# A change to a kernel

A Trainium2 kernel in raw Bass. Each change is traced through the code before it is run; then its result is given, and at the end why.

## The inputs

From the reference program:

~~~python
kernel_name = 'mk_decoder_preln_d1_seqx_r4_4fdc66'
~~~

The reference program's inputs, by name, type and shape:

~~~text
x: float32 [16, 256, 256]
ctx_1024: float32 [16, 77, 256]
L0_attn_W: float32 [256, 768]
L0_xattn_Wq: float32 [256, 256]
L0_xattn_bq: float32 [256]
L0_xattn_Wk: float32 [256, 256]
L0_xattn_bk: float32 [256]
L0_xattn_Wv: float32 [256, 256]
L0_xattn_bv: float32 [256]
L0_ffn_Wfc_s: float32 [256, 1024]
L0_ffn_bfc_s: float32 [1024]
L0_ffn_Wproj_s: float32 [1024, 256]
L0_ffn_bproj_s: float32 [256]
L0_ffn_Wr: float32 [256, 8]
L0_ffn_Wfc: float32 [8, 256, 1024]
L0_ffn_bfc: float32 [8, 1024]
L0_ffn_Wproj: float32 [8, 1024, 256]
L0_ffn_bproj: float32 [8, 256]
~~~

## The kernel

This version passes the check below. Parts that the changes do not touch are left out, as marked.

~~~python
import math
from contextlib import ExitStack
import concourse.bass as bass
from concourse import mybir
F32 = mybir.dt.float32
F16 = mybir.dt.float16
I32 = mybir.dt.int32
U32 = mybir.dt.uint32
ALU = mybir.AluOpType
ACT = mybir.ActivationFunctionType
AX = mybir.AxisListType
ds = bass.ds
P = 128
LN_EPS = 1e-5
ATTN_EPS = 1e-6
W_SCALE = 256.0
A_SCALE = 16.0
UNSCALE = 1.0 / (W_SCALE * A_SCALE)
LAG = 4
CONVERT_FROM, CONVERT_EVERY = 32, 6
TOP_SLOT, GATE_SLOT, COUNT_SLOT, PLACE_SLOT = 10, 18, 21, 23
SLOTS = 4
def decoder_layer(nc, x, ctx_in, attn_w, wq_in, bq_in, wk_in, bk_in, wv_in, bv_in,
                  fc_s, bfc_s, proj_s, bproj_s, wr_in, fc, bfc, proj, bproj, out):
    B, S, D = x.shape
    CK = ctx_in.shape[1]
    E, _, H = fc.shape
    T = B * S
    TB = S // P
    TILES = T // P
    DK = D // P
    FC = H // P
    BLK = S
    NSH = T // BLK
    FULL = (2 * T - E * (BLK - 1) + BLK - 1) // BLK
    HALF = 2 * T // P + E - 1 - FULL * TB
    NRT = FULL + HALF
    NBLK = NSH + NRT
    ROW_TILES = FULL * TB + HALF
    ROW = D + E + 1
    HALVES = 2 * (E + 1)
    SCALE = float(D) ** -0.5 / (A_SCALE * A_SCALE)
    assert 2 * E == NSH
    PADS = 3
    SEND_FROM, SEND_BLOCKS = 5, 10
    PAD_STEPS = (ROW_TILES + PADS * TB - 1) // (PADS * TB)
    assert FULL == 25 and HALF == 21 and PAD_STEPS < B
    assert S == 256 and D == 256 and H == 1024 and CK <= P
    rows_dram = nc.dram_tensor("rows_by_expert", [PAD_STEPS * PADS * TB * P, ROW], F32).ap()
    rows16_dram = rows_dram.bitcast(F16)[:, 0:2 * D]
    x2_dram = nc.dram_tensor("x2_residual", [T, D], F32).ap()
    def tiles_in(n):
        return TB if n < FULL else 1
    def rows_of(n):
        first = n * BLK if n < FULL else FULL * BLK + (n - FULL) * P
        return slice(first, first + tiles_in(n) * P)
    def sent(n):
        return sum(tiles_in(m) for m in range(n)) * 16
    def tiles_of(ap, b):
        return ap.rearrange("(b t p) n -> b p t n", t=TB, p=P)[ds(b, 1)].rearrange("b p t n -> p (b t) n")
    out_rows = out.rearrange("b s d -> (b s) d")
    x_rows = x.rearrange("b s d -> (b s) d")
    with ExitStack() as stack:
        def sb(name, shape, dt):
            return stack.enter_context(nc.sbuf_tensor(name, shape, dt))
        def pb(name, shape, dt=F32):
            return stack.enter_context(nc.psum_tensor(name, shape, dt))
        def sem(name):
            return stack.enter_context(nc.semaphore(name))
        w1 = sb("w1_parts", [P, HALVES * 2048], F16)
        w2 = sb("w2_parts", [P, HALVES * 2048], F16)
        rows = sb("rows", [P, TILES, ROW], F32)
        rows16 = rows[:, :, :].bitcast(F16)
        rows_i = rows[:, :, :].bitcast(I32)
        stage1 = sb("stage_w1", [P, 1024], F32)
        stage2 = sb("stage_w2", [P, 4, 256], F32)
# ... lines 77 to 99 left out
        MW = ROW - D
        FW = MW * TB + 512 + 1024 + 512 + 1024 + 1024 + 256
        fbuf = sb("expert_buffers", [P, FW], F32)
        at = [0]
        def cut(n):
            at[0] += n
            return fbuf[:, at[0] - n:at[0]]
# ... lines 107 to 116 left out
        token = [sb(f"token{i}", [P, TB], I32) for i in range(SLOTS)]
        def words(w, first, halves):
            return w[:, first * 2048:(first + halves) * 2048].bitcast(F32)
        store = w2[:, 8 * 2048:16 * 2048].rearrange("p (b t l k n) -> p b t l k n", b=B, t=TB, l=2, k=DK)
        regions = [[words(w1, 12, 4), 0, 4096], [words(w1, 4, 4), 0, 4096], [words(w2, 4, 4), 0, 4096],
                   [words(w2, 0, 4), 0, 4096], [words(w1, 0, 4), 0, 4096]]
        def lend(n, pattern=None, **dims):
            for r in regions:
                if r[2] - r[1] >= n:
                    r[1] += n
                    ap = r[0][:, r[1] - n:r[1]]
                    return ap.rearrange(pattern, **dims) if pattern else ap
            raise ValueError("no room")
# ... lines 130 to 154 left out
        prob = lend(TB * CK, "p (t n) -> p t n", t=TB)
        probT = lend(S)
        wr = lend(DK * E, "p (k n) -> p k n", k=DK)
        wr16 = lend(DK * E).bitcast(F16).rearrange("p (k l n) -> p k l n", k=DK, l=2)
        pad_row = lend(ROW)
        bias_rows = lend(P)
        wq = xn[1]
        wkT, wqT = halves32[1].rearrange("p (k n) -> p k n", k=DK), xn[2]
        key_bias = fold_cols[:, 0:DK]
        row_cols = fold_cols[:, DK:2 * DK]
        row_bias = fold_cols[:, 2 * DK:2 * DK + 1]
        flat_stage = [stage1[:, :], stage2[:, :, :].rearrange("p c n -> p (c n)")]
        scratch_words = words(w1, 8, 4)
        route = [[scratch_words, 0, 4096]]
        def scratch(n):
            route[0][1] += n
            assert route[0][1] <= route[0][2]
            return scratch_words[:, route[0][1] - n:route[0][1]]
        TE = TILES * E
        def te(ap):
            return ap.rearrange("p (t e) -> p t e", e=E)
        hot = [te(scratch(TE)) for _ in range(2)]
        gated = te(scratch(TE))
        picked = scratch(TE).bitcast(F16)[:, 0:TE]
        logits = te(scratch(TE))
# ... lines 180 to 226 left out
        sc_ps = bank7[:, 0:TB * CK].rearrange("p (t n) -> p t n", t=TB)
        pT_ps = bank7[:, 0:S]
        pv_ps = bank0[:, :].rearrange("p (t n) -> p t n", t=TB)
        lg_ps = bank6[:, 0:TILES * E].rearrange("p (t n) -> p t n", t=TILES)
        wT_ps = [bank7[:, :].rearrange("p (k n) -> p k n", k=DK), bank6[:, :].rearrange("p (k n) -> p k n", k=DK)]
        fold_ps = bank7[:, :].rearrange("p (k n) -> p k n", k=DK)
        cols_ps = bank6[:, 0:2 * DK + 1]
        biasT_ps = bank0[:, 0:NB1 + 2 * DK]
        count_ps = bank6[:, :].rearrange("p (j n) -> p j n", j=2)
        hid = [bank_st[:, 0, :], bank_st[:, 1, :], bank3[:, :], bank7[:, :]]
        ysum = [bank_kv[:, c, :].rearrange("p (t n) -> p t n", t=TB) for c in range(2)]
        s = {}
        for name in ("proj_loaded0 proj_loaded1 proj_hi proj_lo const_loaded x_loaded ctx_loaded w1_loaded w2_loaded "
                     "x2_stored pads_stored ones_set ident_set pow_set biasT_done bias_ready sixteen_set wr_hi wr_ready "
                     "sums_step stats_step var_ready rstd_ready xn1_ready xn2_ready xn3_ready "
                     "hi1_ready hi2_ready hi3_ready lo1_ready lo2_ready lo3_ready turned1 turned2 turned3 "
                     "shift_ready kv_done q_done expk_ready v_copied expq_ready reluk_ready reluq_ready kfeat_ready qfeat_ready "
                     "state_done state_copied attn_done z_step x1_ready "
                     "wkT_done wqT_done wkT_copied wqT_copied fold_done cols_done fold_hi wv_hi cols_hi fold_ready "
                     "ctxT_done ctxT_hi ctxT_lo k2v2_done key_hi key_ready v2_ready "
                     "scores_done smax_step smax_ready p_ready rinv_ready pT_done pT_copied pv_done x2_ready "
                     "logits_done top_step below_set w1_hi w2_hi w1_lo w2_lo "
                     "route_step route_iota exp_gate counts_done picked_ready routed rows_sent "
                     "up_done gelu_done g_hi g_hi_act g_ready down_done y_read y_ready "
                     "meta_taken carried meta_loaded xT_loaded0 xT_loaded1 xh_loaded0 xh_loaded1 xh_loaded2 xh_loaded3 x2blk_loaded b2_loaded "
# ... lines 252 to 254 left out
        def live(b):
            return not isinstance(b, int) or 0 <= b < B
        def got(eng, name, b):
            eng.wait_ge(s[name], b + 1)
        def got_if(eng, name, b):
            if isinstance(b, int):
                b = min(b, B - 1)
                if b < 0:
                    return
            eng.wait_ge(s[name], b + 1)
        def apart(eng):
            eng.wait_ge(s["ones_set"], 1)
        def steps(eng, step, first, end):
            for i in range(-2, first):
                step(i)
            with eng.Fori(first, end) as i:
                step(i)
            for i in range(end, B + LAG + 1):
                step(i)
        def half_of(i):
            return 2 * E + i if isinstance(i, int) and i in (0, 1) else None
        def stream(eng, body):
            body(0, 0, False, None)
            for G in range(1, NSH):
                body(G, G % 2, False, "shared")
            body(NSH, 0, True, "shared", slot=0, nth=1)
            for n in range(1, NRT):
                body(NSH + n, n % 2, True, "routed", slot=n % SLOTS, nth=n // 2 + 1)
        def width(G):
            return P * tiles_in(G - NSH)
        FIRST_HALF = NSH + FULL
        LAG_FULL, LAG_HALF = 2, 6
        LAST = B - 1
        def split_by_act(c):
            return c < FC * NSH and (c < CONVERT_FROM or c % 2 == 1)
        def act_splits(c):
            return sum(split_by_act(k) for k in range(min(c + 1, FC * NSH)))
        def converting(c, at):
            half = (c - at - CONVERT_FROM) // CONVERT_EVERY
            if (c - at - CONVERT_FROM) % CONVERT_EVERY == 0 and 0 <= half < NSH:
                return half
            return None
        def fetches(G):
            return FIRST_HALF - HALF <= G < FIRST_HALF
        def is_last(G):
            return isinstance(G, int) and G == NBLK - 1
        def next_kind(G, routed):
            if is_last(G):
                return None
            return "routed" if routed or (isinstance(G, int) and G == NSH - 1) else "shared"
        w1_half = fc.rearrange("e (k p) f -> (e k) p f", p=P)
        w2_half = proj.rearrange("e (h c p) n -> (e h) p c n", p=P, c=4)
        @block.sync
        def _(sp):
            def load(dst, src):
                sp.dma_start(dst, src).then_inc(s["const_loaded"], 16)
            sp.dma_start(rows[:, 0:TB, 0:D], tiles_of(x_rows, 0)).then_inc(s["x_loaded"], 16)
            for k in range(DK):
                rows_k = slice(k * P, (k + 1) * P)
                sp.dma_start(flat_stage[k][:, 0:3 * D], attn_w[rows_k, :]).then_inc(s[f"proj_loaded{k}"], 16)
            load(wq, wq_in.rearrange("(k p) n -> p k n", p=P))
            load(wk, wk_in.rearrange("(k p) n -> p k n", p=P))
            load(wv, wv_in.rearrange("(k p) n -> p k n", p=P))
            load(wr, wr_in.rearrange("(k p) n -> p k n", p=P))
            load(bias_rows[0:E * FC, :], bfc.rearrange("e (c p) -> (e c) p", p=P))
            load(bias_rows[E * FC:NB1, :], bfc_s.rearrange("(c p) -> c p", p=P))
            load(bias_rows[NB1:NB1 + DK, :], bq_in.rearrange("(k p) -> k p", p=P))
            load(bias_rows[NB1 + DK:NB1 + 2 * DK, :], bk_in.rearrange("(k p) -> k p", p=P))
            load(bv, bv_in.rearrange("(a n) -> a n", a=1).broadcast_to([P, D]))
            w1_shared = fc_s.rearrange("(k p) f -> k p f", p=P)
            w2_shared = proj_s.rearrange("(h c p) n -> h p c n", p=P, c=4)
            def load_half(half, before):
                shared = isinstance(half, int) and half >= 2 * E
                a = w1_shared[half - 2 * E] if shared else w1_half[ds(half, 1)].rearrange("a p f -> p (a f)")
                c = w2_shared[half - 2 * E] if shared else w2_half[ds(half, 1)].rearrange("a p c n -> p (a c) n")
                sp.wait_ge(s["w1_lo"], before)
                sp.dma_start(stage1[:, :], a).then_inc(s["w1_loaded"], 16)
                sp.wait_ge(s["w2_lo"], before)
                sp.dma_start(stage2[:, :, :], c).then_inc(s["w2_loaded"], 16)
            def turn_norm(n, b):
                got(sp, f"lo{n + 1}_ready", b)
                got_if(sp, "q_done" if n == 0 else "scores_done", b - 1)
                sp.dma_start_transpose(xnT[n].rearrange("p t l k n -> p (t l k) n"),
                                       halves16[n].rearrange("p t l n -> p (t l n)")).then_inc(s[f"turned{n + 1}"], 16)
            def load_x(b):
                if 1 <= b < B:
                    sp.wait_ge(s["x_loaded"], b * 16)
                    sp.dma_start(rows[:, ds(b * TB, TB), 0:D], tiles_of(x_rows, b)).then_inc(s["x_loaded"], 16)
            def turn_third(b):
                got(sp, "lo3_ready", b)
                got_if(sp, "logits_done", b - 1)
                for tt in range(TB):
                    sp.dma_start_transpose(store[:, ds(b, 1), tt].rearrange("p b l k n -> p (b l k) n"),
                                           rows16[:, ds(b * TB + tt, 1), 0:2 * D].rearrange("p a n -> p (a n)"))\
                        .then_inc(s["turned3"], 16)
            def store_x2(b):
                got(sp, "x2_ready", b)
                sp.wait_ge(s["x2_stored"], b * 16)
                sp.dma_start(tiles_of(x2_dram, b), rows[:, ds(b * TB, TB), 0:D]).then_inc(s["x2_stored"], 16)
            def step(i):
                if isinstance(i, int) and i == 0:
                    sp.wait_ge(s["proj_lo"], 1)
                if (half := half_of(i)) is not None:
                    load_half(half, half - 2 * E)
                if i > 0:
                    load_x(i + 3)
# ... lines 361 to 364 left out
                if live(i - 1):
                    b = i - 1
                    sp.wait_ge(s["ctxT_done"], b)
                    sp.dma_start(ctx_sb[0:CK, :], ctx_in[ds(b, 1)].rearrange("b s d -> s (b d)"))\
                        .then_inc(s["ctx_loaded"], 16)
                if live(i - 3):
                    store_x2(i - 3)
# ... lines 372 to 382 left out
            for i in range(-2, LAST + 3):
                step(i)
            load_half(0, 2)
            turn_third(LAST - 1)
            store_x2(LAST)
            def load_b2(G, e):
                sp.wait_ge(s["y_read"], G)
                src = bproj_s.rearrange("(a n) -> a n", a=1) if isinstance(e, int) else bproj[ds(e, 1)]
                sp.dma_start(b2blk, src.broadcast_to([P, D])).then_inc(s["b2_loaded"], 16)
            def finish_shared(G, parity):
                got(sp, "y_ready", G)
                sp.dma_start(tiles_of(out_rows, G), ybuf[parity]).then_inc(s[f"y_stored{parity}"], 16)
            def shared_block(G, parity):
                if isinstance(G, int) and G == 0:
                    sp.wait_ge(s["x2_stored"], B * 16)
                else:
                    sp.wait_ge(s["y_ready"], G)
                sp.dma_start(x2blk, tiles_of(x2_dram, G)).then_inc(s["x2blk_loaded"], 16)
                load_b2(G, E)
                if not (isinstance(G, int) and G == 0):
                    finish_shared(G - 1, 1 - parity)
            shared_block(0, 0)
            turn_third(LAST)
            sp.wait_ge(s["logits_done"], B)
            sp.wait_ge(s["pads_stored"], PAD_STEPS * 16)
            for c in range(FC, FC * NSH - 2):
                if (half := converting(c, -1)) is not None and half > 0:
                    load_half(half, half + 2)
                if c % FC == 3 and c < FC * (NSH - 1):
                    shared_block(c // FC, c // FC % 2)
            sp.wait_ge(s["rows_sent"], 2 * TILES * 16)
            def load_rows(n):
                sp.wait_ge(s["meta_taken"], n)
                sp.dma_start(meta[:, 0:tiles_in(n), :],
                             rows_dram[rows_of(n), D:ROW].rearrange("(t p) w -> p t w", p=P)).then_inc(s["meta_loaded"], 16)
            def load_xT(n):
                if n >= 2:
                    sp.wait_ge(s["up_done"], FC * (NSH + n - (1 if n < FULL + 2 else 3)))
                if n < FULL:
                    sp.dma_start_transpose(xT[n % 2].rearrange("p l k n -> p (l k) n"),
                                           rows16_dram[rows_of(n), :]).then_inc(s[f"xT_loaded{n % 2}"], 16)
                else:
                    m = (n - FULL) % 4
                    sp.dma_start_transpose(xT_half[m].rearrange("p l k n -> p (l k) n"),
                                           rows16_dram[rows_of(n), :]).then_inc(s[f"xh_loaded{m}"], 16)
            def expert_of(n):
                return sp.value_load(blk_expert[0:1, ds(n, 1)], min_val=0, max_val=E - 1)
# ... lines 430 to 447 left out
        def _(pool):
# ... lines 449 to 460 left out
            def convert_lo(half, before):
                pool.wait_ge(s["w1_hi"], before + 1)
                pool.tensor_tensor(w1[:, ds(half * 2048 + 1024, 1024)], stage1[:, :], w1[:, ds(half * 2048, 1024)],
                                   ALU.subtract).then_inc(s["w1_lo"], 1)
            def step(i):
                if (half := half_of(i)) is not None:
                    convert_lo(half, half - 2 * E)
                if not isinstance(i, int) or i < B + LAG - 1:
                    pool.wait_ge(s["var_ready"], i + 3)
                    pool.tensor_tensor(rstd[:, :], var_eps[:, :], minus_half[:, :], ALU.pow)\
                        .then_inc(s["rstd_ready"], 1)
# ... lines 472 to 513 left out
        def _(act):
            def copy(dst, src, name):
                act.activation(dst, src, ACT.Copy).then_inc(s[name], 1)
            def convert_w1(half, before):
                act.wait_ge(s["w1_loaded"], (before + 1) * 16)
                act.activation(w1[:, ds(half * 2048, 1024)], stage1[:, :], ACT.Copy, scale=W_SCALE)
                act.activation(stage1[:, :], stage1[:, :], ACT.Copy, scale=W_SCALE).then_inc(s["w1_hi"], 1)
            def convert_w2(half, before):
                act.wait_ge(s["w2_loaded"], (before + 1) * 16)
                act.activation(w2[:, ds(half * 2048, 1024)], flat_stage[1], ACT.Copy, scale=W_SCALE)\
                    .then_inc(s["w2_hi"], 1)
            def high(n, b):
                got(act, f"xn{n + 1}_ready", b)
                if not (isinstance(b, int) and b == 0):
                    act.wait_ge(s[f"turned{n + 1}"], 16 * b)
                act.activation(halves16[n][:, :, 0, :], xn[n], ACT.Copy, scale=A_SCALE).then_inc(s[f"hi{n + 1}_ready"], 1)
            def norm_first(b):
                act.wait_ge(s["shift_ready"], b)
                got(act, "lo1_ready", b - 1)
                for t in range(TB):
                    op = act.activation(xn[0][:, t, :], rows[:, b * TB + t, 0:D], ACT.Identity,
                                        bias=shift[:, t:t + 1], scale=rstd[:, t:t + 1])
                op.then_inc(s["xn1_ready"], 1)
            def exp_scores(b):
                got(act, "smax_ready", b)
                got_if(act, "pT_done", b - 1)
                for tt in range(TB):
                    op = act.activation(prob[:, tt, :], sc_ps[:, tt, :], ACT.Exp, bias=nbias[:, tt:tt + 1],
                                        scale=SCALE, accum_out=psum_p[:, tt:tt + 1])
                op.then_inc(s["p_ready"], 1)
            def high_third(b):
                got(act, "xn3_ready", b)
                act.wait_ge(s["x2_stored"], (b + 1) * 16)
                act.activation(rows16[:, ds(b * TB, TB), 0:D], xn[2], ACT.Copy, scale=A_SCALE)\
                    .then_inc(s["hi3_ready"], 1)
            def copy_prob(b):
                got(act, "pT_done", b)
                got_if(act, "pv_done", b - 1)
                copy(probT[0:CK, :], pT_ps[0:CK, :], "pT_copied")
# ... lines 553 to 609 left out
                    act.activation(fold_cols, cols_ps, ACT.Copy, scale=A_SCALE).then_inc(s["cols_hi"], 1)
                    act.wait_ge(s["cols_hi"], 1)
            high(0, 0)
            for k in range(DK):
                act.wait_ge(s[f"proj_loaded{k}"], 16)
                act.activation(proj16[:, k, 0, :], flat_stage[k][:, 0:3 * D], ACT.Copy, scale=W_SCALE)\
                    .then_inc(s["proj_hi"], 1)
            for i in range(-2, LAST + 3):
                step(i)
            exp_scores(LAST)
            high_third(LAST - 1)
            copy_prob(LAST)
            def convert_last(half, w, stage, loaded, done):
                act.wait_ge(s[loaded], (HALVES - 2 * E + half + 1) * 16)
                act.activation(w[:, half * 2048:half * 2048 + 1024], stage, ACT.Copy, scale=W_SCALE).then_inc(s[done], 1)
            bias_expert = {}
            def body(G, parity, routed, before, at_start=False, slot=0, prior=None, nth=None):
                def expert_of(n):
                    return act.value_load(blk_expert[0:1, ds(n, 1)], min_val=0, max_val=E - 1)
                e = E
                if routed:
                    e = bias_expert[G] if G in bias_expert else expert_of(G - NSH)
                for f in range(FC):
                    if f == 4 and fetches(G):
                        bias_expert[G + HALF] = expert_of(G + HALF - NSH)
                    got(act, "up_done", FC * G + f)
                    c = FC * G + f
                    at = slice(0, width(G))
                    spare = g32[f % 2]
                    if G >= FIRST_HALF:
                        pair = (c - FC * FIRST_HALF) // 2
                        spare = g32[pair % 2]
                        at = slice(f % 2 * P, f % 2 * P + P)
                        if f % 2 == 0:
                            act.wait_ge(s["g_ready"], FC * FIRST_HALF + pair - 1 if pair < 2 else c - 2)
                    elif c >= 2:
                        act.wait_ge(s["g_ready"], c - 1)
                    bias = bias_cols[:, ds(e * FC + f, 1)]
                    act.activation(spare[:, at], hid[c % 4][:, 0:width(G)], ACT.Gelu_apprx_tanh, bias=bias,
                                   scale=UNSCALE).then_inc(s["gelu_done"], 1)
                    if split_by_act(c):
                        if c >= 4:
                            act.wait_ge(s["down_done"], c - 3)
                        got(act, "gelu_done", c)
                        act.activation(gs[f % 4][:, 0, :], spare[:, :], ACT.Copy, scale=A_SCALE)\
                            .then_inc(s["g_hi_act"], 1)
                    if (half := converting(c, 2)) is not None:
                        convert_last(half, w1, stage1[:, :], "w1_loaded", "w1_hi")
                    if (half := converting(c, 4)) is not None:
                        convert_last(half, w2, flat_stage[1], "w2_loaded", "w2_hi")
                    if c == 2:
                        high_third(LAST)
            stream(act, body)
        @block.vector
        def _(dve):
            route_count = [0]
            top_count = [0]
            def chain(op, name, count, own=False):
                op.then_inc(s[name], 1)
                if own:
                    apart(dve)
                dve.wait_ge(s[name], count)
            def layer_norm(n, b):
                got_if(dve, f"hi{n + 1}_ready", b - 1)
                if n == 1 and isinstance(b, int) and b == 0:
                    dve.wait_ge(s["cols_done"], 1)
                for t in range(TB):
                    r = rows[:, ds(b * TB + t, 1), 0:D].rearrange("p a n -> p (a n)")
                    op = dve.tensor_scalar(xn[n][:, t, :], r, mv[:, n, t, 0:1],
                                           rstd[:, n * TB + t:n * TB + t + 1], ALU.subtract, ALU.mult)
                op.then_inc(s[f"xn{n + 1}_ready"], 1)
            def low(n, b):
                got(dve, f"hi{n + 1}_ready", b)
                dve.scalar_tensor_tensor(halves16[n][:, :, 1, :], xn[n], A_SCALE, halves16[n][:, :, 0, :],
                                         ALU.mult, ALU.subtract).then_inc(s[f"lo{n + 1}_ready"], 1)
            def split_w2(half, before):
                dve.wait_ge(s["w2_hi"], before + 1)
                dve.scalar_tensor_tensor(w2[:, ds(half * 2048 + 1024, 1024)], flat_stage[1], W_SCALE,
                                         w2[:, ds(half * 2048, 1024)], ALU.mult, ALU.subtract).then_inc(s["w2_lo"], 1)
            def top_two(part):
                of = [top[:, j, :].rearrange("p (t a) -> p t a", a=1).broadcast_to([P, TILES, E]) for j in range(2)]
                at_e = place_at.rearrange("p (t a) -> p t a", a=1).broadcast_to([P, TILES, E])
                below = below_e[:, :].rearrange("p (a e) -> p a e", a=1).broadcast_to([P, TILES, E])
                if part == 0:
                    got(dve, "logits_done", LAST)
                    dve.wait_ge(s["below_set"], 1)
                    count_top(dve.tensor_copy(below_e, below_i))
                    count_top(dve.tensor_scalar(logits, lg_ps, UNSCALE, None, ALU.mult))
                elif part == 1:
                    count_top(dve.tensor_reduce(top[:, 0, :], logits, AX.X, ALU.max))
                    count_top(dve.tensor_tensor(chosen, logits, of[0], ALU.is_equal))
                elif part == 2:
                    count_top(dve.tensor_tensor(chosen, chosen, below, ALU.mult))
                    count_top(dve.tensor_reduce(place_at, chosen, AX.X, ALU.min))
                elif part == 3:
                    count_top(dve.tensor_tensor(hot[0], below, at_e, ALU.is_equal))
                    count_top(dve.scalar_tensor_tensor(logits, hot[0], -3.0e38, logits, ALU.mult, ALU.add))
                elif part == 4:
                    count_top(dve.tensor_reduce(top[:, 1, :], logits, AX.X, ALU.max))
                    count_top(dve.tensor_tensor(chosen, logits, of[1], ALU.is_equal))
                elif part == 5:
                    count_top(dve.tensor_tensor(chosen, chosen, below, ALU.mult))
                    count_top(dve.tensor_reduce(place_at, chosen, AX.X, ALU.min))
                elif part == 6:
                    count_top(dve.tensor_tensor(hot[1], below, at_e, ALU.is_equal))
                    then(dve.tensor_tensor(dlog, top[:, 1, :], top[:, 0, :], ALU.subtract))
                else:
                    dve.wait_ge(s["route_iota"], 5)
                    then(dve.tensor_copy(iota_blk, iota_blk_i))
                    dve.tensor_tensor(picked.rearrange("p (t e) -> p t e", e=E), hot[0], hot[1], ALU.add)\
                        .then_inc(s["picked_ready"], 1)
            def count_top(op):
                top_count[0] += 1
                chain(op, "top_step", top_count[0])
            def sums(i, n, b, last):
                apart(dve)
                if n == 0:
                    dve.wait_ge(s["x_loaded"], (b + 1) * 16)
                else:
                    got(dve, "x1_ready" if n == 1 else "x2_ready", b)
                for tt in range(TB):
                    op = dve.bn_stats(stats[:, n, tt, :], rows[:, b * TB + tt, 0:D])
                if last:
                    op.then_inc(s["sums_step"], 1)
            def score_max(b):
                got(dve, "scores_done", b)
                got_if(dve, "p_ready", b - 1)
                chain(dve.reduce_max(nmax[:, :], sc_ps, AX.X, negate=True), "smax_step", b + 1)
                dve.tensor_scalar(nbias[:, :], nmax[:, :], SCALE, None, ALU.mult).then_inc(s["smax_ready"], 1)
            def low_third(b):
                got(dve, "hi3_ready", b)
                dve.scalar_tensor_tensor(rows16[:, ds(b * TB, TB), D:2 * D], xn[2], A_SCALE,
                                         rows16[:, ds(b * TB, TB), 0:D], ALU.mult, ALU.subtract)\
                    .then_inc(s["lo3_ready"], 1)
            def invert_sum(b):
                got(dve, "p_ready", b)
                dve.reciprocal(rinv[:, :], psum_p[:, :]).then_inc(s["rinv_ready"], 1)
            def add_context(b):
                got(dve, "rinv_ready", b)
                got(dve, "pv_done", b)
                for tt in range(TB):
                    r = rows[:, b * TB + tt, 0:D]
                    op = dve.scalar_tensor_tensor(r, pv_ps[:, tt, :], rinv[:, tt:tt + 1], r, ALU.mult, ALU.add)
                op.then_inc(s["x2_ready"], 1)
            def variances(i, sums_of):
                apart(dve)
                dve.wait_ge(s["sums_step"], i + 3)
                for n, b in sums_of:
                    for tt in range(TB):
                        op = dve.bn_aggr(mv[:, n, tt, :], stats[:, n, tt, :])
                chain(op, "stats_step", i + 3)
                dve.tensor_scalar(var_eps[:, :].rearrange("p (n t) -> p n t", n=3), mv[:, :, :, 1], LN_EPS, None,
                                  ALU.add).then_inc(s["var_ready"], 1)
            def step(i):
# ... lines 764 to 773 left out
                if i == -1:
                    layer_norm(0, 0)
                    low(0, 0)
                    for k in range(DK):
                        dve.wait_ge(s["proj_hi"], k + 1)
                        op = dve.scalar_tensor_tensor(proj16[:, k, 1, :], flat_stage[k][:, 0:3 * D], W_SCALE,
                                                      proj16[:, k, 0, :], ALU.mult, ALU.subtract)
                    op.then_inc(s["proj_lo"], 1)
                elif live(i + 1):
                    dve.scalar_tensor_tensor(shift[:, :], mv[:, 0, :, 0], -1.0, rstd[:, 0:TB], ALU.mult, ALU.mult)\
# ... lines 784 to 814 left out
                if live(i):
                    got(dve, "reluk_ready", i)
                    dve.scalar_tensor_tensor(kfeat, expk, 1.0, kfeat, ALU.min, ALU.add).then_inc(s["kfeat_ready"], 1)
                if live(i - 3):
                    add_context(i - 3)
# ... lines 820 to 831 left out
                if live(i):
                    got(dve, "reluq_ready", i)
                    dve.scalar_tensor_tensor(qfeatT, expq, 1.0, qfeatT, ALU.min, ALU.add).then_inc(s["qfeat_ready"], 1)
                if i == 1:
                    dve.wait_ge(s["fold_hi"], 1)
# ... lines 837 to 861 left out
            def then(op):
                route_count[0] += 1
                chain(op, "route_step", route_count[0])
            def over_e(ap):
                return ap.rearrange("p (t a) -> p t a", a=1).broadcast_to([P, TILES, E])
            def over_t(ap):
                return ap.rearrange("p (a e) -> p a e", a=1).broadcast_to([P, TILES, E])
            def route(part):
                if part == 0:
                    dve.wait_ge(s["exp_gate"], 1)
# ... lines 872 to 932 left out
                else:
# ... lines 934 to 938 left out
                    if part == 19:
                        dve.tensor_copy(dest[:, :, :], dest_f).then_inc(s["routed"], 1)
            def evacuate(G, parity, shared, prior=None):
                dve.wait_ge(s["down_done"], FC * (G + 1))
                dve.wait_ge(s["b2_loaded"], 16 * (G + 1))
                if not (isinstance(G, int) and G == 0):
                    if isinstance(G, int) and G in (NSH, NSH + 1):
                        dve.wait_ge(s[f"y_stored{parity}"], 16 * (NSH // 2))
                    elif shared:
                        if not (isinstance(G, int) and G < 2):
                            dve.wait_ge(s[f"y_stored{parity}"], 16 * prior)
                    else:
                        dve.wait_ge(s["y_added"], sent(G - (NSH + 1)))
                if G >= FIRST_HALF:
                    y = ybuf[parity][:, 0, :]
                    chain(dve.scalar_tensor_tensor(y, ysum[parity][:, 0, :], UNSCALE, b2blk, ALU.mult, ALU.add),
                          "y_part", G - FIRST_HALF + 1)
                    dve.scalar_tensor_tensor(y, ysum[parity][:, 1, :], UNSCALE, y, ALU.mult, ALU.add)\
                        .then_inc(s["y_read"], 1)
                    dve.wait_ge(s["y_read"], G + 1)
                    dve.tensor_scalar(y, y, gate[parity][:, 0:1], None, ALU.mult).then_inc(s["y_ready"], 1)
                    return
                for t in range(TB):
                    op = dve.scalar_tensor_tensor(ybuf[parity][:, t, :], ysum[parity][:, t, :], UNSCALE, b2blk,
                                                  ALU.mult, ALU.add)
                op.then_inc(s["y_read"], 1)
                dve.wait_ge(s["y_read"], G + 1)
                if shared:
                    dve.wait_ge(s["x2blk_loaded"], 16 * (G + 1))
                    dve.tensor_tensor(ybuf[parity], ybuf[parity], x2blk, ALU.add).then_inc(s["y_ready"], 1)
                else:
                    for t in range(TB):
                        op = dve.tensor_scalar(ybuf[parity][:, t, :], ybuf[parity][:, t, :], gate[parity][:, t:t + 1], None, ALU.mult)
                    op.then_inc(s["y_ready"], 1)
            def split_last(half, w, stage, ready, done, chunk):
                dve.wait_ge(s[ready], HALVES - 2 * E + half + 1)
                cols = slice(chunk * 512, chunk * 512 + 512)
                op = dve.scalar_tensor_tensor(w[:, half * 2048 + 1024:half * 2048 + 2048][:, cols], stage[:, cols], W_SCALE,
                                              w[:, half * 2048:half * 2048 + 1024][:, cols], ALU.mult, ALU.subtract)
                if chunk == 1:
                    op.then_inc(s[done], 1)
            gate_expert = {}
            def body(G, parity, routed, before, at_start=False, slot=-1, prior=None, nth=None):
                def expert_of(n):
                    return dve.value_load(blk_expert[0:1, ds(n, 1)], min_val=0, max_val=E - 1)
                for f in range(FC):
                    if f == 4 and fetches(G):
                        gate_expert[G + HALF] = expert_of(G + HALF - NSH)
                    c = FC * G + f
                    if G < FIRST_HALF:
                        got(dve, "gelu_done", c)
                        if c >= 4:
                            dve.wait_ge(s["down_done"], c - 3)
                        g = gs[f % 4]
                        if split_by_act(c):
                            dve.wait_ge(s["g_hi_act"], act_splits(c))
                        else:
                            chain(dve.tensor_scalar(g[:, 0, :], g32[f % 2], A_SCALE, None, ALU.mult),
                                  "g_hi", c + 1 - act_splits(c))
                        dve.scalar_tensor_tensor(g[:, 1, :], g32[f % 2], A_SCALE, g[:, 0, :], ALU.mult, ALU.subtract)\
                            .then_inc(s["g_ready"], 1)
                    elif f % 2 == 1:
                        pair = (c - FC * FIRST_HALF) // 2
                        got(dve, "gelu_done", c)
                        dve.wait_ge(s["down_done"], FC * FIRST_HALF + pair - 3 if pair < 4 else c - 7)
                        g = gs[pair % 4]
                        dve.tensor_scalar(g[:, 0, :], g32[pair % 2], A_SCALE, None, ALU.mult).then_inc(s["g_hi"], 2)
                        dve.wait_ge(s["g_hi"], c + 1 - act_splits(c))
                        dve.scalar_tensor_tensor(g[:, 1, :], g32[pair % 2], A_SCALE, g[:, 0, :], ALU.mult, ALU.subtract)\
                            .then_inc(s["g_ready"], 2)
                    if c == 1:
                        dve.wait_ge(s["rstd_ready"], LAST + 6)
                        layer_norm(2, LAST)
                    elif c == 2:
                        low_third(LAST)
                    elif TOP_SLOT <= c < TOP_SLOT + 8:
                        top_two(c - TOP_SLOT)
                    elif GATE_SLOT <= c < GATE_SLOT + 3:
                        route(c - GATE_SLOT)
                    elif PLACE_SLOT <= c < PLACE_SLOT + 17:
                        route(c - PLACE_SLOT + 3)
                    if f == (2 if G < FIRST_HALF else 5) and G > 0:
                        evacuate(G - 1, 1 - parity, shared=before == "shared", prior=(G - 1) // 2 if isinstance(G, int) else prior)
                    for chunk in range(2):
                        if (half := converting(c, 3 + chunk)) is not None:
                            split_last(half, w1, stage1[:, :], "w1_hi", "w1_lo", chunk)
                        if (half := converting(c, 5 + chunk)) is not None and half < NSH - 1:
                            split_last(half, w2, flat_stage[1], "w2_hi", "w2_lo", chunk)
                        if c == FC * NSH - 1:
                            split_last(NSH - 1, w2, flat_stage[1], "w2_hi", "w2_lo", chunk)
                    if f == (6 if G < FIRST_HALF else 7) and next_kind(G, routed) == "routed":
                        n = G + (1 - NSH)
                        expert = gate_expert[NSH + n] if NSH + n in gate_expert else expert_of(n)
                        dve.wait_ge(s["meta_loaded"], 16 * (n + 1))
                        if not (isinstance(n, int) and n < SLOTS):
                            dve.wait_ge(s["y_added"], sent(n - (SLOTS - 1)))
                        nt = tiles_in(n)
                        dve.tensor_copy(gate[1 - parity][:, 0:nt],
                                        meta[:, 0:nt, ds(expert, 1)].rearrange("p t a -> p (t a)"))
                        dve.tensor_copy(token[(slot + 1) % SLOTS][:, 0:nt], meta[:, 0:nt, E].bitcast(I32))\
                            .then_inc(s["meta_taken"], 1)
            stream(dve, body)
            evacuate(NBLK - 1, (NBLK - 1) % 2, shared=False)
        @block.tensor
        def _(pe):
            def tile(t):
                return slice(t * P, (t + 1) * P)
            PASSES = ((0, 0), (0, 1), (1, 0))
            def transpose_weight(dst, w):
                for k in range(DK):
                    for m in range(DK):
                        op = pe.transpose(dst[:, m, tile(k)], w[:, k, tile(m)], ident[:, :])
                return op
# ... lines 1052 to 1082 left out
            def turn_prob(b):
                got(pe, "p_ready", b)
                for t in range(TB):
                    op = pe.transpose(pT_ps[0:CK, tile(t)], prob[:, t, :], ident[:, :])
                op.then_inc(s["pT_done"], 1)
            def weigh_values(b):
                got(pe, "pT_copied", b)
                if b == 0:
                    pe.wait_ge(s["bias_ready"], 1)
                got_if(pe, "x2_ready", b - 1)
                for t in range(TB):
                    op = pe.matmul(pv_ps[:, t, :], probT[0:CK, tile(t)], v2[0:CK, :], start=True, stop=True)
                op.then_inc(s["pv_done"], 1)
            def route_logits(b):
                pe.wait_ge(s["turned3"], 16 * TB * (b + 1))
                if b == 0:
                    pe.wait_ge(s["wr_ready"], 1)
                for t in range(TB):
                    for k in range(DK):
                        for a, c in PASSES:
                            op = pe.matmul(lg_ps[:, b * TB + t, :], store[:, b, t, a, k, :], wr16[:, k, c, :],
                                           start=(k, a, c) == (0, 0, 0), stop=(k, a, c) == (DK - 1, 1, 0))
                op.then_inc(s["logits_done"], 1)
            def step(i):
# ... lines 1107 to 1118 left out
                if live(i - 2):
                    b = i - 2
                    pe.wait_ge(s["ctx_loaded"], (b + 1) * 16)
                    if b == 0:
                        pe.wait_ge(s["fold_ready"], 1)
# ... lines 1124 to 1137 left out
                if live(i):
                    if isinstance(i, int) and i == 0:
                        pe.wait_ge(s["proj_lo"], 1)
                    pe.wait_ge(s["turned1"], 16 * (i + 1))
                    for t in range(TB):
# ... lines 1143 to 1155 left out
                if isinstance(i, int) and i == 0:
                    pe.wait_ge(s["const_loaded"], 9 * 16)
                    n = NB1 + 2 * DK
                    pe.transpose(biasT_ps, bias_rows[0:n, :], ident[0:n, 0:n]).then_inc(s["biasT_done"], 1)
# ... lines 1160 to 1229 left out
            def down_lagging(d):
                G = d // FC
                down(G, G % 2, experts[G], d % FC)
            def body(G, parity, routed, before, at_start=False, slot=0, prior=None, nth=None):
                def expert_of(n):
                    return pe.value_load(blk_expert[0:1, ds(n, 1)], min_val=0, max_val=E - 1)
                if isinstance(G, int) and G == NSH:
                    pe.wait_ge(s["routed"], 1)
                    pe.wait_ge(s["w1_lo"], HALVES)
                e = E
                if routed:
                    e = experts[G] if G in experts else expert_of(G - NSH)
                experts[G] = e
                lag = LAG_FULL if G < FIRST_HALF else LAG_HALF
                for f in range(FC):
                    if f == 0 and G >= FIRST_HALF:
                        m = G - FIRST_HALF
                        pe.wait_ge(s[f"xh_loaded{m % 4}"], 16 * (m // 4 + 1))
                    elif f == 0 and routed:
                        pe.wait_ge(s[f"xT_loaded{parity}"], 16 * nth)
                    if f == 2 and isinstance(G, int) and G == NSH:
                        pe.wait_ge(s["w2_lo"], HALVES)
                    if f == 4 and fetches(G):
                        experts[G + HALF] = expert_of(G + HALF - NSH)
                    up(G, parity, e, f)
                    d = FC * G + f - lag
                    if d >= 0 and not (G == FIRST_HALF and f < LAG_HALF - LAG_FULL):
                        down_lagging(d)
                    c = FC * G + f
                    if c == 1:
                        weigh_values(LAST)
                    elif c == 3:
                        route_logits(LAST - 1)
                    elif c == 9:
                        route_logits(LAST)
                    elif c == COUNT_SLOT:
                        pe.wait_ge(s["ident_set"], 2)
                        pe.wait_ge(s["ones_set"], 1)
                        pe.wait_ge(s["picked_ready"], 1)
                        pe.matmul(count_ps[:, 0, :], earlier[:, :], picked, start=True, stop=True)
                        pe.matmul(count_ps[:, 1, :], ones16[:, :], picked, start=True, stop=True)\
                            .then_inc(s["counts_done"], 1)
                if is_last(G):
                    for d in range(FC * NBLK - lag, FC * NBLK):
                        down_lagging(d)
            pe.wait_ge(s["x1_ready"], B)
            pe.wait_ge(s["w1_lo"], 2)
            pe.wait_ge(s["w2_lo"], 2)
            stream(pe, body)
_INS = ['x', 'ctx_1024', 'L0_attn_W', 'L0_xattn_Wq', 'L0_xattn_bq', 'L0_xattn_Wk', 'L0_xattn_bk', 'L0_xattn_Wv',
        'L0_xattn_bv', 'L0_ffn_Wfc_s', 'L0_ffn_bfc_s', 'L0_ffn_Wproj_s', 'L0_ffn_bproj_s', 'L0_ffn_Wr',
        'L0_ffn_Wfc', 'L0_ffn_bfc', 'L0_ffn_Wproj', 'L0_ffn_bproj']
def kernel(**inputs):
# ... lines 1283 to 1287 left out
    for name in _INS:
        a = np.ascontiguousarray(inputs[name])
        arrays["in_" + name] = a
        args.append(nc.dram_tensor("in_" + name, a.shape, mybir.dt.from_np(a.dtype), kind="ExternalInput").ap())
    out = nc.dram_tensor("out", inputs["x"].shape, F32, kind="ExternalOutput").ap()
# ... lines 1293 to 1296 left out
~~~

## The check

Each version is built for the chip and then run in the instruction-level simulator with its race detector on. The run must end, and the outputs must be finite and agree with the reference within bounds. A version can fail by a data race, a semaphore race, a deadlock, NaN or inf, wrong values, a read of memory that it has not written, or a refusal by the build. The simulator fills memory that was never written with NaN and refuses most reads of bytes that still belong to an earlier tile.

## Change 1, to the kernel above

~~~diff
--- before.py
+++ after.py
@@ -18,7 +18,8 @@
 UNSCALE = 1.0 / (W_SCALE * A_SCALE)
 LAG = 4
 CONVERT_FROM, CONVERT_EVERY = 32, 6
-TOP_SLOT, GATE_SLOT, COUNT_SLOT, PLACE_SLOT = 10, 18, 21, 23
+TOP_SLOT, COUNT_SLOT, ROUTE_SLOT = 10, 19, 21
+ROUTE_ORDER = (3, 4, 5, 6, 7, 8, 0, 1, 2, 9, 10, 11, 12, 13, 14, 15, 16, 17, 18, 19)
 SLOTS = 4
 def decoder_layer(nc, x, ctx_in, attn_w, wq_in, bq_in, wk_in, bk_in, wv_in, bv_in,
                   fc_s, bfc_s, proj_s, bproj_s, wr_in, fc, bfc, proj, bproj, out):
@@ -164,6 +165,9 @@
         row_cols = fold_cols[:, DK:2 * DK]
         row_bias = fold_cols[:, 2 * DK:2 * DK + 1]
         flat_stage = [stage1[:, :], stage2[:, :, :].rearrange("p c n -> p (c n)")]
+        lent_stage = [words(w1, 2 * E - 2 + c, 1) for c in range(2)]
+        def stage_of(half):
+            return lent_stage if in_lent(half) else flat_stage
         scratch_words = words(w1, 8, 4)
         route = [[scratch_words, 0, 4096]]
         def scratch(n):
@@ -236,7 +240,7 @@
         hid = [bank_st[:, 0, :], bank_st[:, 1, :], bank3[:, :], bank7[:, :]]
         ysum = [bank_kv[:, c, :].rearrange("p (t n) -> p t n", t=TB) for c in range(2)]
         s = {}
-        for name in ("proj_loaded0 proj_loaded1 proj_hi proj_lo const_loaded x_loaded ctx_loaded w1_loaded w2_loaded "
+        for name in ("proj_loaded0 proj_loaded1 proj_hi proj_lo const_loaded x_loaded ctx_loaded w1_loaded w2_loaded w1_lent w2_lent "
                      "x2_stored pads_stored ones_set ident_set pow_set biasT_done bias_ready sixteen_set wr_hi wr_ready "
                      "sums_step stats_step var_ready rstd_ready xn1_ready xn2_ready xn3_ready "
                      "hi1_ready hi2_ready hi3_ready lo1_ready lo2_ready lo3_ready turned1 turned2 turned3 "
@@ -290,10 +294,17 @@
         def act_splits(c):
             return sum(split_by_act(k) for k in range(min(c + 1, FC * NSH)))
         def converting(c, at):
+            if c - at == FC * (NSH - 1):
+                return NSH - 1
             half = (c - at - CONVERT_FROM) // CONVERT_EVERY
-            if (c - at - CONVERT_FROM) % CONVERT_EVERY == 0 and 0 <= half < NSH:
+            if (c - at - CONVERT_FROM) % CONVERT_EVERY == 0 and 0 <= half < NSH - 1:
                 return half
             return None
+        def in_lent(half):
+            return half < NSH - 2 and half % 2 == 1
+        def stage_loads(half):
+            lent = (half + 1) // 2
+            return lent if in_lent(half) else 2 + half + 1 - min(lent, NSH // 2 - 1)
         def fetches(G):
             return FIRST_HALF - HALF <= G < FIRST_HALF
         def is_last(G):
@@ -327,10 +338,13 @@
                 shared = isinstance(half, int) and half >= 2 * E
                 a = w1_shared[half - 2 * E] if shared else w1_half[ds(half, 1)].rearrange("a p f -> p (a f)")
                 c = w2_shared[half - 2 * E] if shared else w2_half[ds(half, 1)].rearrange("a p c n -> p (a c) n")
+                at, name = flat_stage, "loaded"
+                if not shared and in_lent(half):
+                    at, name = lent_stage, "lent"
                 sp.wait_ge(s["w1_lo"], before)
-                sp.dma_start(stage1[:, :], a).then_inc(s["w1_loaded"], 16)
+                sp.dma_start(at[0], a).then_inc(s["w1_" + name], 16)
                 sp.wait_ge(s["w2_lo"], before)
-                sp.dma_start(stage2[:, :, :], c).then_inc(s["w2_loaded"], 16)
+                sp.dma_start(at[1].rearrange("p (c n) -> p c n", c=4), c).then_inc(s["w2_" + name], 16)
             def turn_norm(n, b):
                 got(sp, f"lo{n + 1}_ready", b)
                 got_if(sp, "q_done" if n == 0 else "scores_done", b - 1)
@@ -405,9 +419,10 @@
             turn_third(LAST)
             sp.wait_ge(s["logits_done"], B)
             sp.wait_ge(s["pads_stored"], PAD_STEPS * 16)
+            load_half(1, 2)
             for c in range(FC, FC * NSH - 2):
-                if (half := converting(c, -1)) is not None and half > 0:
-                    load_half(half, half + 2)
+                if (half := converting(c, -5)) is not None and half > 1:
+                    load_half(half, half + 1 if half < NSH - 1 else half + 2)
                 if c % FC == 3 and c < FC * (NSH - 1):
                     shared_block(c // FC, c // FC % 2)
             sp.wait_ge(s["rows_sent"], 2 * TILES * 16)
@@ -619,8 +634,12 @@
             exp_scores(LAST)
             high_third(LAST - 1)
             copy_prob(LAST)
-            def convert_last(half, w, stage, loaded, done):
-                act.wait_ge(s[loaded], (HALVES - 2 * E + half + 1) * 16)
+            def convert_last(half, w, stage, name, done):
+                act.wait_ge(s[name + ("lent" if in_lent(half) else "loaded")], stage_loads(half) * 16)
+                if w is w1 and half == NSH - 2:
+                    act.wait_ge(s["w1_lo"], HALVES - 2 * E + half)
+                elif w is w1 and half == NSH - 1:
+                    act.wait_ge(s["w2_lo"], HALVES - 2 * E + half - 1)
                 act.activation(w[:, half * 2048:half * 2048 + 1024], stage, ACT.Copy, scale=W_SCALE).then_inc(s[done], 1)
             bias_expert = {}
             def body(G, parity, routed, before, at_start=False, slot=0, prior=None, nth=None):
@@ -654,9 +673,9 @@
                         act.activation(gs[f % 4][:, 0, :], spare[:, :], ACT.Copy, scale=A_SCALE)\
                             .then_inc(s["g_hi_act"], 1)
                     if (half := converting(c, 2)) is not None:
-                        convert_last(half, w1, stage1[:, :], "w1_loaded", "w1_hi")
+                        convert_last(half, w1, stage_of(half)[0], "w1_", "w1_hi")
                     if (half := converting(c, 4)) is not None:
-                        convert_last(half, w2, flat_stage[1], "w2_loaded", "w2_hi")
+                        convert_last(half, w2, stage_of(half)[1], "w2_", "w2_hi")
                     if c == 2:
                         high_third(LAST)
             stream(act, body)
@@ -1013,17 +1032,15 @@
                         low_third(LAST)
                     elif TOP_SLOT <= c < TOP_SLOT + 8:
                         top_two(c - TOP_SLOT)
-                    elif GATE_SLOT <= c < GATE_SLOT + 3:
-                        route(c - GATE_SLOT)
-                    elif PLACE_SLOT <= c < PLACE_SLOT + 17:
-                        route(c - PLACE_SLOT + 3)
+                    elif ROUTE_SLOT <= c < ROUTE_SLOT + len(ROUTE_ORDER):
+                        route(ROUTE_ORDER[c - ROUTE_SLOT])
                     if f == (2 if G < FIRST_HALF else 5) and G > 0:
                         evacuate(G - 1, 1 - parity, shared=before == "shared", prior=(G - 1) // 2 if isinstance(G, int) else prior)
                     for chunk in range(2):
                         if (half := converting(c, 3 + chunk)) is not None:
-                            split_last(half, w1, stage1[:, :], "w1_hi", "w1_lo", chunk)
+                            split_last(half, w1, stage_of(half)[0], "w1_hi", "w1_lo", chunk)
                         if (half := converting(c, 5 + chunk)) is not None and half < NSH - 1:
-                            split_last(half, w2, flat_stage[1], "w2_hi", "w2_lo", chunk)
+                            split_last(half, w2, stage_of(half)[1], "w2_hi", "w2_lo", chunk)
                         if c == FC * NSH - 1:
                             split_last(NSH - 1, w2, flat_stage[1], "w2_hi", "w2_lo", chunk)
                     if f == (6 if G < FIRST_HALF else 7) and next_kind(G, routed) == "routed":
~~~

### Trace

1. The diff, in order.
 - Constants: `COUNT_SLOT` 21 to 19. Routing starts at `ROUTE_SLOT` 21 in the order 3..8, 0, 1, 2, 9..19.
 - `lent_stage`: two fp32 staging areas of 1024 words, inside `w1` halves 14 and 15.
 - Two semaphores, `w1_lent` and `w2_lent`.
 - `converting`: the last half is pinned at offset 120. `in_lent` and `stage_loads` are new.
 - `load_half`: picks the stage and semaphore.
 - SP: `load_half(1, 2)` before the loop, then loads at `converting(c, -5)` with new thresholds.
 - ACT: `convert_last` gets new waits and sources.
 - DVE: route order, and sources for `split_last`.

2. Sizes. FULL == 25, HALF == 21 and 2E == NSH give E = 8, B = NSH = 16, FC = 8, HALVES = 18, FIRST_HALF = 41. One `w1` half is 2048 fp16 = 1024 fp32 words, so `words(w1, 14 + c, 1)` is exactly [P, 1024]. `at[1].rearrange("p (c n) -> p c n", c=4)` gives [P, 4, 256], the old shape. No SBUF is added.

3. Is the count in `stage_loads` right? Flat loads in order are halves 16, 17, 0, 2, ..., 14, 15. Half 0: 3 - 0 = 3. Half 2: 5 - 1 = 4. Half 12: 15 - 6 = 9. Half 14: 17 - 7 = 10. Half 15: 18 - 7 = 11. Lent: half 1 is 1, half 3 is 2, half 13 is 7. All match the loads each semaphore receives.

4. Is a stage overwritten before its reader is done? Half h reuses the stage of h-2 and waits for `w1_lo` and `w2_lo` at h+1. Half h-2 brings each count to 2 + (h-2) + 1 = h+1. Half 2 waits for 3 (half 0), half 13 for 14 (half 11), half 14 for 15 (half 12). Half 15 reuses the flat stage of half 14 and waits for 17 = 2 + 14 + 1. Each DMA semaphore therefore never has two loads of one stage in flight, and the DMA page's rule of the full 16 is kept.

5. Do conversions of halves 14 and 15 destroy lent bytes still being read? Half 14 of `w1` overlays the `w1` stage of half 13. ACT waits `w1_lo` >= 2 + 14 = 16, which DVE reaches on splitting half 13 at c = 110 + 4 = 114. ACT is at c = 118. Half 15 of `w1` overlays the `w2` stage of half 13. ACT waits `w2_lo` >= 2 + 15 - 1 = 16, reached at c = 116, with ACT at c = 122. DVE's own low-part writes follow `w1_hi`. Both overlays are ordered.

6. Who else owned `w1` halves 14 and 15? They belong to the first region of `lend`, used for attention temporaries. `load_half(1, 2)` follows `logits_done` >= B and `pads_stored`. Some allocations are left out, so the full list of tenants cannot be formed; `hot`, `gated`, `picked` and `logits` are in `w1` halves 8 to 11.

7. Routing order. `top_two(7)` at c = 17 raises `picked_ready`; PE at c = 19 waits for it and writes bank 6. `lg_ps`, also in bank 6, was last read at c = 10 by DVE, ahead of `picked_ready`. The bodies of `route` are left out in part. Routing now ends at c = 40, and half 8 of `w1`, over the scratch, is converted at c = 82. `chain` counts itself with `route_count`, so reordering keeps DVE's own counts consistent.

8. Do the SP queue's blocking waits still let the shared blocks through? Half h is issued at loop value c = 27 + 6h. For h = 2 that is 39: SP waits `w2_lo` >= 3, which half 0 gives at DVE c = 32 + 6 = 38. Middle, h = 8: c = 75, waits for 9, given by half 6 at DVE c = 74. `shared_block(9)` at 75 comes after, needed by `evacuate(9)` at DVE c = 82, so 74 is reached without it. For h = 14: c = 111, waits for 15, given by half 12 at c = 110; `shared_block(13)` was already issued at 107.

9. Last trip: `converting(115, -5)` sees 120 = FC * (NSH - 1) and returns 15. SP calls `load_half(15, 17)`. The next statement at the same c is `if c % FC == 3 and c < FC * (NSH - 1)`: 115 % 8 = 3, so `shared_block(14, 0)` comes behind it in SP's program order.
 - `w1_lo` >= 17 comes from half 14 at DVE c = 116 + 4 = 120, reachable.
 - `w2_lo` >= 17 comes from half 14's `w2` split. Chunk 0 is at c = 121, chunk 1 at c = 116 + 6 = 122, and only `if chunk == 1` increments.

10. What does DVE do at c = 122? That is G = 15, f = 2. The body first meets `if f == (2 if G < FIRST_HALF else 5) and G > 0: evacuate(G - 1, ...)`, then the `for chunk in range(2)` loop. `evacuate(14)` waits `dve.wait_ge(s["b2_loaded"], 16 * (G + 1))` = 240. The fifteenth `b2_loaded` increment is made by `load_b2(14, E)` inside `shared_block(14, 0)`. It is queued behind `sp.wait_ge(s["w2_lo"], 17)`.
 So SP waits for DVE's split at c = 122, and DVE, before that split, waits for SP's `shared_block(14)`. This is a cycle.

11. Could anything break the cycle? Blocks 0 to 13 give `b2_loaded` 14 * 16 = 224, less than 240. The printed increments are only in `load_b2` on SP, and later blocks come after this loop. `w2_lo` before the split is 2 + 14 = 16. Before the change, half 15 was loaded at c = 121, after `shared_block(14)`, and the load at c = 115 was half 14 with threshold 16, given at DVE c = 116. So the old order had no cycle. It does not depend on timing: both waits are in fixed program order on their queues.

12. Remaining places. ACT's conversion of `w2` half 15 at c = 124 waits for the eleventh `w2_loaded`, which never comes. PE would then stall too, but these are consequences. Operands stay legal: ACT and DVE read SBUF fp32 and write SBUF fp16.

13. Weighing. Staging counts and the overlays on halves 14 and 15 close by `stage_loads` and the two added ACT waits. Unseen tenants of the lent region and the reordered `route` are possible but unshown faults. The cycle between SP at c = 115 and DVE at c = 122 holds on every schedule. The forecast is that the kernel stops near the end of the shared blocks, in a deadlock.

Verdict before the run: it deadlocks (chance of passing: 4 in 100).

### Result

The version deadlocked.

~~~text
DeadlockException: Deadlock detected!
simulate(): machine quiescent with 41 timeline(s) still parked — deadlock:
  core 0 I-15092: parked on SemWait { wait: SyncWait { sync_type: semaphore, id: 196, ant_name: Some("g_ready"), wait_mode: sem_ge_imm, wait_value: Some(124), wait_reg: None }, receive_overhead_ns: 29 }
  core 0 I-1511
~~~

## Trying a fix

Steps 9 to 11 found this cycle. The cut message parks on `g_ready` >= 124, but DVE, held at c = 122 in `evacuate(14)`, has raised only 123. A repair must issue `shared_block(14, 0)` before SP's `w2_lo` >= 17 wait; swapping the two statements keeps both thresholds.

~~~diff
--- before.py
+++ after.py
@@ -422,8 +422,8 @@
             load_half(1, 2)
             for c in range(FC, FC * NSH - 2):
+                if c % FC == 3 and c < FC * (NSH - 1):
+                    shared_block(c // FC, c // FC % 2)
                 if (half := converting(c, -5)) is not None and half > 1:
                     load_half(half, half + 1 if half < NSH - 1 else half + 2)
-                if c % FC == 3 and c < FC * (NSH - 1):
-                    shared_block(c // FC, c // FC % 2)
             sp.wait_ge(s["rows_sent"], 2 * TILES * 16)
             def load_rows(n):
~~~

`shared_block(14)` waits only for `evacuate(13)` at DVE c = 114, so `b2_loaded` reaches 240 and DVE can split half 14 at c = 122. SP then loads half 15 for ACT at c = 124. The swap also moves loads 4, 8 and 12 behind blocks 6, 9 and 12, whose evacuations are earlier than the conversions concerned. The remaining risk is a fault after c = 122, or wrong routing values, which the deadlock hid. Chance of passing: 86 in 100.

The patched version passed the check.

The run confirms that the deadlock is gone and nothing it hid fails the check; on a chip it was not run. The patch cures the fault and drops no part of the change, though loads 4, 8 and 12 now queue behind shared blocks. "whose evacuations are earlier" is false: blocks 6, 9 and 12 are evacuated at c = 58, 82 and 106, where ACT converts those `w1` halves. Earlier are `evacuate(5)`, `evacuate(8)` and `evacuate(11)`, for which those blocks wait. "A repair must issue" is too strict: running DVE's split of half 14 before `evacuate(14)` at c = 122 would also break this cycle, though that was not run.

## Why change 1 failed

The deciding rule comes from the code: a wait cannot end when its only supplier is queued behind another wait that needs the first. The earlier kernel loaded half 15 at c = 121, behind `shared_block(14, 0)`. A chip would hang too, though this was not run; the Trainium skill's page on debugging hangs lists unsatisfiable semaphore waits as a cause.

The trace in hindsight. The forecast was right. Steps 9 and 10 decided it, and step 11 closed the ways out; all three hold.

Step 6 (tenants of the lent region) and step 7 (bodies of `route`) rested partly on left-out lines. The patched version keeps both the lent stages and the new route order, so the simulator found no fault in either; that settles nothing about a chip.

To carry over. When a prefetch is moved earlier on a queue that also carries loads for other consumers, find the increment its wait needs, and check that the engine giving it does not first wait for a load queued behind the prefetch. Do this separately for a last trip that has its own index or threshold.
